# A change to a kernel

A Trainium2 kernel in Tile. Each change is traced through the code before it is run; then its result is given, and at the end why.

## The inputs

From the reference program:

~~~python
kernel_name = 'mk_xattn_ffn_d1_seqx_r2_b9cb98'
~~~

The reference program's inputs, by name, type and shape:

~~~text
x: float32 [16, 512, 512]
ctx_1024: float32 [16, 120, 512]
L0_xattn_Wq: float32 [512, 512]
L0_xattn_Wk: float32 [512, 512]
L0_xattn_Wv: float32 [512, 512]
L0_xattn_Wo: float32 [512, 512]
L0_ffn_w_gate: float32 [1536, 512]
L0_ffn_w_up: float32 [1536, 512]
L0_ffn_w_down: float32 [512, 1536]
~~~

## The kernel

This version passes the check below. Parts that the changes do not touch are left out, as marked.

~~~python
import math
from contextlib import ExitStack
import concourse.bass as bass
import concourse.tile as tile
from concourse import bass_isa, mybir
from concourse.bass import ts
from concourse._compat import with_exitstack
F32 = mybir.dt.float32
F32R = mybir.dt.float32r
I32 = mybir.dt.int32
I16 = mybir.dt.int16
U16 = mybir.dt.uint16
# ... lines 13 to 15 left out
AX = mybir.AxisListType
PSUM = bass.MemoryType.PSUM
DRAM = bass.MemoryType.DRAM
P = 128
# ... lines 20 to 52 left out
):
    nc = tc.nc
    B, S, D = x.shape
    SK = cx.shape[1]
    FF = w_gate.shape[0]
    ND = D // P
    NF = FF // P
    NQ = S // P
    NG = NH // HG
    BC = 4
# ... lines 63 to 65 left out
    const = ctx.enter_context(tc.tile_pool(name="const", bufs=1))
# ... lines 67 to 73 left out
    max_x = const.tile([P, B * NQ], F32, name="max_x")
    xq_d = [dram.tile([P, NQ, ND, P], I16, name=f"xq_{b}") for b in range(B)]
    wg_d, wu_d, wd_d = (dram.tile([P, NF, 3, D], F32, name=f"w{k}_d") for k in "gud")
    x1_d = [dram.tile([NQ, P, D], F32, name=f"x1_{b}") for b in range(B)]
    g_d, u_d, p_d = (dram.tile([B, P, 2, NF, S // 2], F32, name=f"{n}_d") for n in "gup")
# ... lines 79 to 82 left out
    def inverse_std(pool, var, rstd, nm):
        ve, r0, h = (
            pool.tile([P, NQ], F32, tag=f"ln_{k}", name=f"{k}_{nm}")[:, : var.shape[1]]
# ... lines 86 to 93 left out
    class WeightBlock:
        def __init__(self, pool, bank, w, o, keep, nm):
            self.pool, self.bank, self.w, self.o, self.keep = pool, bank, w, o, keep
            self.nm, self.tag, self.I = f"{nm}_{o}", nm, w.shape[1]
        def load(self):
            self.wt = self.pool.tile(
                [P, self.I], F32, tag=f"raw_{self.tag}", name=f"wt_{self.nm}", bufs=1
            )
            nc.sync.dma_start(self.wt, self.w[ts(self.o, P), :])
        def quantize(self):
            pool, I, tag, nm = self.pool, self.I, self.tag, self.nm
            nb = I // WBLOCK
            wb = self.wt.rearrange("p (n k) -> p n k", k=WBLOCK)
            s = pool.tile([P, nb], F32, tag=f"s_{tag}", name=f"ws_{nm}", bufs=1)
            nc.vector.tensor_reduce(s, wb, AX.X, ALU.max, apply_absolute_value=True)
            nc.vector.tensor_scalar(s, s, 1.0 / 7.0, SCALE_MIN, ALU.mult, ALU.max)
            r = pool.tile([P, nb], F32, tag=f"r_{tag}", name=f"wr_{nm}", bufs=1)
            nc.vector.reciprocal(r, s)
            q = pool.tile([P, I], I16, tag=f"q_{tag}", name=f"wq_{nm}", bufs=1)
            qb = q.rearrange("p (n k) -> p n k", k=WBLOCK)
            nc.vector.tensor_tensor(
                qb, wb, r.unsqueeze(2).to_broadcast([P, nb, WBLOCK]), ALU.mult
            )
            nc.vector.tensor_scalar(q, q, 7.0, -8.0, ALU.min, ALU.max)
            nc.vector.tensor_tensor(
                wb, qb, s.unsqueeze(2).to_broadcast([P, nb, WBLOCK]), ALU.mult
            )
        def turn(self, c):
            tp = self.bank(f"tp_{self.nm}_{c}")
            for i in range(4):
                nc.tensor.transpose(tp[:, ts(i, P)], self.wt[:, ts(4 * c + i, P)], ident)
            def rest():
                hf = self.wt[:, ts(c, 512)]
                hi = hf.bitcast(I32)
                lo, mix = (
                    self.pool.tile([P, 512], F32, tag=f"rot_{k}", name=f"w{k}_{self.nm}_{c}", bufs=2)
                    for k in "ta"
                )
                nc.vector.tensor_scalar(hi, tp.bitcast(I32), HI_BITS, None, ALU.bitwise_and)
                nc.vector.tensor_tensor(lo, tp, hf, ALU.subtract)
                nc.scalar.mul(lo, lo, SPLIT)
                nc.gpsimd.tensor_tensor(mix, lo, hf, ALU.subtract)
                for k, t in enumerate((mix, lo, hf)):
                    self.keep(c, k, t)
            return rest
    with ExitStack() as at:
        wpool = at.enter_context(tc.tile_pool(name="at_w", bufs=1))
        p2 = at.enter_context(tc.tile_pool(name="at_2", bufs=2))
        at.enter_context(tc.manual_schedule(engines={ENG.PE, ENG.DVE, ENG.Activation}))
# ... lines 143 to 151 left out
        def transposed(src, rows, dst, nm):
            n = src.shape[1] // P
            tp = bank(f"tp_{nm}").rearrange("p (n r) -> p n r", r=P)
            for i in range(n):
                nc.tensor.transpose(tp[:, i, :rows], src[:, ts(i, P)], ident[:rows, :rows])
            nc.scalar.copy(dst, tp[:, :n, :rows])
# ... lines 158 to 170 left out
        class Keys:
            def __init__(self, c):
                self.c = c
                self.cT = p2.tile([P, ND, SKC], F32, tag="cT", name=f"cT_{c}", bufs=1)
                self.vt = p2.tile([SK, BC, D], F32, tag="vt", name=f"vt_{c}")
                self.kT = p2.tile([P, NG, BC, P], F32, tag="kT", name=f"kT_{c}")
                if c == 0:
                    self.ct = p2.tile([SK, BC, D], F32, tag="vt", name="ct_0")
                    for i in range(BC):
                        nc.sync.dma_start(self.ct[:, i, :], cx[i])
                self.parts = [
                    (f, i) for f in (self.context, self.value, self.key) for i in range(BC)
                ]
            def go_on(self, n):
                for _ in range(n):
                    if self.parts:
                        f, i = self.parts.pop(0)
                        f(i)
            def context(self, i):
                if self.c == 0:
                    ct = self.ct[:, i, :]
                else:
                    ct = p2.tile([SK, D], F32, tag="ct", name=f"ct_{self.c}_{i}")
                    nc.sync.dma_start(ct, cx[self.c * BC + i])
                transposed(ct, SK, self.cT[:, :, ts(i, SK)], f"c_{self.c}_{i}")
            def value(self, i):
                ps = bank(f"vp_{self.c}_{i}")
                for d in range(ND):
                    nc.tensor.matmul(
                        ps[:SK], lhsT=self.cT[:, d, ts(i, SK)], rhs=wv_sb[:, d, :],
# ... lines 201 to 203 left out
            def key(self, g):
                ps = bank(f"kp_{self.c}_{g}")[:, :SKC]
                for d in range(ND):
                    nc.tensor.matmul(
                        ps, lhsT=wk_sb[:, d, ts(g, P)], rhs=self.cT[:, d, :],
                        start=(d == 0), stop=(d == ND - 1),
                    )
                bc = lambda t: t.unsqueeze(1).to_broadcast([P, BC, SK])
                rotate(self.kT[:, g, :, :SK], ps, bc(cos_k), bc(sin_k), f"k_{self.c}_{g}")
                nc.gpsimd.tensor_copy(self.kT[:, g, :, SK:], self.kT[:, g, :, : P - SK])
        class Element:
            def __init__(self, b):
                self.b = b
                self.xt = p2.tile([P, NQ, D], F32, tag="xt", name=f"xt_{b}", bufs=4)
                nc.sync.dma_start(self.xt, x[b].rearrange("(q p) d -> p q d", p=P))
# ... lines 219 to 236 stand in the diff
                for d in range(ND):
                    nc.tensor.matmul(
                        ps, lhsT=wq_sb[:, d, ts(g, P)], rhs=self.xnT[:, d, :],
                        start=(d == 0), stop=(d == ND - 1),
                    )
                def rest():
                    qT = p2.tile([P, S], F32, tag="qT", name=f"qT_{nm}", bufs=5)
                    rotate(qT, ps, cos_q, sin_q, f"q_{nm}")
                    self.qs.append(qT)
                return rest
# ... lines 247 to 250 left out
            def scores(self, g, kT):
                b, qT = self.b, self.qs[g]
                self.st = [
                    ps_st.tile([P, 2, S], F32, tag="st", name=f"st_{b}_{g}_{i}") for i in range(2)
                ]
                for h in range(HG):
                    nc.tensor.matmul(
                        self.st[h // 2][:, h % 2, :], lhsT=kT[ts(h, DK), g, b % BC, :],
                        rhs=qT[ts(h, DK), :], start=True, stop=True, skip_group_check=True,
                    )
                self.mt = mts[(b * NG + g) % 2]
                for i in range(2):
                    nc.vector.tensor_reduce(
                        self.mt[:, 2 * i : 2 * i + 2, :NB],
                        self.st[i].rearrange("p h (c j) -> p h c j", j=DK),
                        AX.X, ALU.max, apply_transpose=True,
                    )
            def maxima(self, g):
                nm = f"{self.b}_{g}"
                tp = bank(f"tm_{nm}")[:, :P]
                nc.tensor.transpose(tp, self.mt.rearrange("p h c -> p (h c)"), ident)
                mx = p2.tile([P, DK], F32, tag="mx", name=f"mx_{nm}")
                nc.vector.tensor_reduce(
                    mx, tp.rearrange("p (a i) -> p i a", i=DK), AX.X, ALU.max
                )
                t = p2.tile([P, NB, DK], F32, tag="nm", name=f"nm_{nm}", bufs=1)
                nc.vector.tensor_tensor(
                    t, mx.unsqueeze(1).to_broadcast([P, NB, DK]),
                    nrow[:, :NB].unsqueeze(2).to_broadcast([P, NB, DK]), ALU.mult,
                )
                self.nm = t.rearrange("p c i -> p (c i)")
            def exponentials(self, g):
                for h in range(HG):
                    nc.tensor.matmul(
                        self.st[h // 2][:, h % 2, :], lhsT=ones[ts(h, DK), :],
                        rhs=self.nm[ts(h, DK), :],
                        start=False, stop=True, skip_group_check=True,
                    )
                self.e[g] = []
                for i in range(2):
                    e = p2.tile([SK, 2, S], F32, tag="e", name=f"e_{self.b}_{g}_{i}", bufs=4)
                    nc.scalar.activation(e, self.st[i][:SK], AF.Exp)
                    self.e[g].append(e)
            def values(self, g, vt):
                b, e = self.b, self.e.pop(g)
                pv = bank(f"pv_{b}_{g}")
                for h in range(HG):
                    nc.tensor.matmul(
                        pv[ts(h, DK), :], lhsT=vt[:, b % BC, ts(g * HG + h, DK)],
                        rhs=e[h // 2][:, h % 2, :], start=True, stop=True,
                    )
                for h in range(HG):
                    nc.tensor.matmul(
                        self.sm[ts(h, DK), :], lhsT=sel[:SK, g, :], rhs=e[h // 2][:, h % 2, :],
# ... lines 305 to 311 left out
            def divide(self, g, part=slice(0, S)):
                n = part.stop - part.start
                ps = bank(f"rp_{self.b}_{g}_{part.start}")[:, :n]
# ... lines 315 to 319 left out
            def output(self, q):
                ps = bank(f"op_{self.b}_{q}")
                for g in range(NG):
                    nc.tensor.matmul(
                        ps, lhsT=self.ao[:, g, ts(q, P)], rhs=wo_sb[:, g, :],
                        start=(g == 0), stop=(g == NG - 1),
                    )
                def rest():
                    b, x1 = self.b, self.xt[:, q, :]
                    nc.vector.tensor_tensor(x1, ps, x1, ALU.add)
                    row_stats(p2, x1, ln_mv[:, b, q, :], f"f_{b}_{q}")
                return rest
            def inverse(self, q=slice(0, NQ)):
                b = self.b
                inverse_std(p2, ln_mv[:, b, q, 1], ln_rstd[:, b, q], f"f_{b}_{q.start}")
# ... lines 335 to 350 stand in the diff
        el = {0: Element(0)}
        wk_sb = load_weight(wk, "wk_sb")
        cos_q = wpool.tile([P, S], F32, name="cos_q")
        sin_q = wpool.tile([P, S], F32, name="sin_q")
# ... lines 355 to 357 left out
        el[1] = Element(1)
# ... lines 359 to 364 left out
        nc.vector.tensor_reduce(sign, swap, AX.X, ALU.add, negate=True)
# ... lines 366 to 369 left out
        nc.vector.tensor_reduce(
            row, ident.rearrange("p (h r) -> p r h", r=DK), AX.X, ALU.add
# ... lines 372 to 380 left out
        for h in range(HG):
            nc.vector.memset(rep[ts(h, DK), :, ts(h, DK)], 1.0)
# ... lines 383 to 394 left out
        def gate_weight(o):
            return WeightBlock(
                p2, bank, w_gate, o, lambda c, k, t: nc.sync.dma_start(wg_d[:, o, k, :], t), "wg"
            )
        first = [ahead.tile([P, 2, D], F32, tag="a", name=f"first_{i}") for i in range(2)]
        def first_tokens(q):
            t = first[q // 2][:, q % 2, :]
            nc.sync.dma_start(t, x1_d[0][q])
            nc.gpsimd.tensor_scalar(
                t, t, ln_mv[:, 0, q, 0:1], ln_rstd[:, 0, q : q + 1], ALU.subtract, ALU.mult
            )
            transposed(t, P, t.rearrange("p (d t) -> p d t", t=P), f"first_{q}")
        for q in range(NQ):
            el[0].stats(q)
# ... lines 409 to 462 stand in the diff
                    for i in range(NG):
                        old.divide(i)
# ... lines 465 to 491 stand in the diff
        last.reciprocals(halves[0])
        for g in range(NG):
            last.divide(g, halves[0])
# ... lines 495 to 500 stand in the diff
        for q in range(NQ):
            rest()
            last.inverse(slice(q, q + 1))
# ... lines 504 to 512 stand in the diff
    ff = ctx.enter_context(tc.tile_pool(name="ff", bufs=1))
    ps_tp = ctx.enter_context(tc.tile_pool(name="psf_tp", bufs=2, space=PSUM))
    max_g = small.tile([P, NCH], F32, name="max_g")
    top_g = small.tile([P, NCH], F32, name="top_g")
# ... lines 517 to 519 left out
    size = dict(apply_absolute_value=True)
    def bank(nm):
        return ps_tp.tile([P, 512], F32, tag="tp", name=nm)
    def over_all(parts, nm):
        n = len(parts)
        m = small.tile([P, n], F32, name=f"part_{nm}")
        for i, t in enumerate(parts):
            nc.vector.tensor_reduce(m[:, i : i + 1], t, AX.X, ALU.max)
        line = bank(f"line_{nm}")
        nc.tensor.transpose(line[:n, :P], m, ident)
        m1 = small.tile([n, 1], F32, name=f"one_{nm}")
        nc.vector.tensor_reduce(m1, line[:n, :P], AX.X, ALU.max)
# ... lines 532 to 545 left out
    class Pieces:
        def __init__(self, pool, tag, shape, bufs, nm):
            self.mix, self.lo, self.hi = (
                pool.tile(shape, F32R, tag=f"{tag}{k}", name=f"{tag}{k}_{nm}", bufs=bufs)
                for k in ("m", "l", "h")
            )
        def all(self):
# ... lines 553 to 564 stand in the diff
        nc.vector.tensor_tensor(
            as_runs(p.lo, q), q, as_runs(p.hi, q).bitcast(F32), ALU.subtract
        )
        nc.vector.scalar_tensor_tensor(
# ... lines 569 to 573 left out
    def sums(ps, j, n, ks, lhs, rhs):
        for k in ks:
# ... lines 576 to 582 left out
    halves = lambda t: t.rearrange("p f (h t) -> p h f t", t=H)
    part = lambda t, b, f: t[b, :, :, 2 * f : 2 * f + 2, :]
    with ExitStack() as gu:
# ... lines 586 to 589 left out
        class Tokens:
            def __init__(self, b, nm):
                self.b, self.nm, self.p = b, f"{nm}_{b}", []
                self.q = xpool.tile([P, NQ, ND, P], I16, tag="xq", name=f"xq_{self.nm}", bufs=2)
            def high(self, engine=nc.vector):
                d = len(self.p)
                self.p.append(Pieces(xpool, "x", [P, S], 8, f"{self.nm}_{d}"))
                split_high(self.p[d], self.q[:, :, d, :], engine)
            def low(self):
                d = len(self.p) - 1
                split_low(self.p[d], self.q[:, :, d, :])
            def split(self):
                self.high()
                self.low()
        class Chunk:
            def __init__(self, w, x, b, f):
                self.w, self.x, self.b, self.f = w, x, b, f
                self.nm = f"{w.nm}_{b}_{f}"
            def begin(self):
                self.ps = ps_mm.tile([P, 2, S], F32, tag="mm", name=f"mm_{self.nm}")
                lhs = lambda j, d: self.w.made[2 * self.f + j][0][:, ts(d, P)]
# ... lines 611 to 616 left out
            def divide(self):
                nc.scalar.mul(self.ps, self.ps, MIXED)
            def rest(self):
# ... lines 620 to 626 stand in the diff
                self.t = xpool.tile([P, 2, 2, H], F32, tag="t", name=f"t_{self.nm}", bufs=4)
                nc.scalar.copy(self.t, halves(self.ps))
                nc.sync.dma_start(part(dst, self.b, self.f), self.t)
            def largest(self, maxes, **how):
                i = self.b * N2 + self.f
                nc.vector.tensor_reduce(maxes[:, i : i + 1], self.t, AX.XYZ, ALU.max, **how)
        wprep = tc.tile_pool(name="ff_wp", bufs=1)
        wp = wprep.__enter__()
# ... lines 635 to 641 stand in the diff
        for i, t in enumerate(first):
            nc.vector.tensor_scalar(
                xs[0].q[:, 2 * i : 2 * i + 2], t.rearrange("p q (d t) -> p q d t", t=P),
                r_x, None, ALU.mult,
            )
        def load(b):
            xs[b] = Tokens(b, "g")
            xs[b].x1 = wp.tile([P, NQ, D], F32, tag="x1t", name=f"x1t_{b}", bufs=1)
            nc.sync.dma_start(xs[b].x1, x1_d[b].rearrange("q p d -> p q d"))
        def normalize(b):
            for q in range(NQ):
                nc.gpsimd.tensor_scalar(
                    xs[b].x1[:, q, :], xs[b].x1[:, q, :],
                    ln_mv[:, b, q, 0:1], ln_rstd[:, b, q : q + 1], ALU.subtract, ALU.mult,
                )
        def quantize(b):
            xi = wp.tile([P, NQ * D], I16, tag="xi", name=f"xi_{b}")
            nc.scalar.activation(
                xi, xs[b].x1.rearrange("p q d -> p (q d)"), AF.Copy, scale=r_x
            )
            nc.sync.dma_start_transpose(xs[b].q.rearrange("p q d t -> p (q d) t"), xi)
            nc.sync.dma_start(xq_d[b], xs[b].q)
        def up_weight(o):
            keep = lambda c, k, t: nc.sync.dma_start(wu_d[:, o, k, :], t)
            w = WeightBlock(wp, bank, w_up, o, keep, "wu")
            rest = []
            return [
                w.load, w.quantize, lambda: rest.append(w.turn(0)), lambda: rest.pop()()
            ]
        def down_weight(o):
            keep = lambda c, k, t: nc.sync.dma_start(
                wd_d[:, 4 * c : 4 * c + 4, k, ts(o, P)], t.rearrange("p (i q) -> p i q", q=P)
            )
            w = WeightBlock(wp, bank, w_down, o, keep, "wd")
            rest = []
            def turn(c):
                if rest:
                    rest.pop()()
                if c < NF // 4:
                    rest.append(w.turn(c))
            return [w.load, w.quantize, *(lambda c=c: turn(c) for c in range(NF // 4 + 1))]
        for d in range(ND):
            xs[0].high(nc.vector if d < 2 else nc.gpsimd)
# ... lines 685 to 691 stand in the diff
        chunks = [Chunk(wg, b, b, f) for b in range(B) for f in range(N2)]
        chunks += [Chunk(wu, b, b, f) for b in order for f in range(N2)]
        xu = {}
        turns = []
        def tokens_of(i):
            b = chunks[i].b
            return xs[b] if i < NCH or b in order[:2] else xu[b]
        def step(i, before=None, middle=None, after=None):
            nxt = chunks[i + 1] if i + 1 < len(chunks) else None
            if nxt:
                nxt.x = tokens_of(i + 1)
                nxt.begin()
# ... lines 704 to 707 left out
            if nxt:
                nxt.divide()
            if middle:
                middle()
            chunks[i].rest()
            if after:
                after()
        chunks[0].x = xs[0]
# ... lines 716 to 718 left out
        for b in range(B):
            for f in range(N2):
                i = b * N2 + f
                def middle():
                    if f == (0 if b else 2) and b + 1 < B:
                        quantize(b + 1)
                def after():
                    if i > 0:
                        chunks[i - 1].largest(max_g, **size)
# ... lines 728 to 734 stand in the diff
                        normalize(b + 2)
                    if f == 0 and 1 <= b <= NF:
                        ups.extend(up_weight(b - 1))
                    if f == 3 and b % 3 == 2 and b < NF:
                        downs.extend(down_weight(b // 3))
                    for jobs in (downs, ups):
# ... lines 741 to 747 stand in the diff
        by_half = rows.rearrange("p (b h f) -> p b h f", b=B, h=2)
        ap = gu.enter_context(tc.tile_pool(name="ff_act", bufs=2))
        class Gate:
            def __init__(self, g, n, nm):
                self.g, self.n, self.nm = g, n, nm
            def sigmoid(self):
                self.q = ap.tile([P, self.n], I16, tag=f"gq{self.n}", name=f"gq_{self.nm}")
# ... lines 755 to 768 left out
        def gate_load(k):
            if k < NCH:
                c = gate_order[k]
                gt = ap.tile([P, 2, 2, H], F32, tag="gt", name=f"gt_{k}", bufs=6)
                nc.sync.dma_start(gt, part(g_d, c.b, c.f))
                gates[k] = Gate(flat(gt), 2 * S, f"{k}")
                gates[k].tile = gt
# ... lines 776 to 779 left out
        def gate_product(k):
            c, g = gate_order[k], gates[k]
            g.po = ap.tile([P, 2, 2, H], F32, tag="po", name=f"po_{k}")
            nc.gpsimd.tensor_tensor(flat(g.po), flat(g.tile), flat(c.t), ALU.mult)
        def gate_rows(k):
            c = gate_order[k]
            nc.vector.tensor_reduce(
                by_half[:, c.b, :, c.f], gates.pop(k).po, AX.XY, ALU.max, **size
            )
        sig, lag = [], 2
        for k in range(NCH):
            if k in (NCH - 5, NCH - 2):
                lag -= 1
                sig.append([k - lag - 1, k - lag])
            else:
                sig.append([k - lag] if k >= lag else [])
        times = [[]] + sig
        sig.append([])
# ... lines 798 to 806 left out
        R = 2 * H
        NR = NF * S // R
        multiplied, reduced = [], []
        for k in range(NCH):
# ... lines 811 to 814 left out
                    gates[j].sigmoid()
            def middle():
                for j in sig[k]:
# ... lines 818 to 824 stand in the diff
                    b = order[n + 2]
# ... lines 826 to 832 stand in the diff
            for j in times[k]:
                gate_times(j)
            while multiplied:
                gate_rows(multiplied.pop(0))
            step(i, before, middle, None)
            for j in times[k]:
                gate_product(j)
                multiplied.append(j)
            if k == 0:
                chunks[NCH - 1].largest(max_g, **size)
                chunks[NCH - 1].largest(top_g)
            else:
                chunks[i - 1].largest(max_u, **size)
# ... lines 846 to 849 left out
            if k == 3:
# ... lines 851 to 854 left out
                top.times()
                scales_of_p()
                low = small.tile([P, 1], F32, name="low")
# ... lines 858 to 871 stand in the diff
        while len(multiplied) > 1:
            gate_rows(multiplied.pop(0))
        chunks[-1].largest(max_u, **size)
        m_u = over_all([max_u], "u")
        gate_rows(multiplied.pop(0))
        best = small.tile([P, 8], F32, name="best")
        nc.vector.max(best, rows)
        at = small.tile([P, 8], mybir.dt.uint32, name="at")
        nc.vector.max_index(at, best, rows)
        here = small.tile([P, 1], F32, name="here")
        nc.vector.tensor_copy(here, at[:, 0:1])
        elem = small.tile([P, 1], I32, name="elem")
        nc.vector.tensor_scalar(
            elem, here, -(NR - 1) / 2.0, 1.0 / NR, ALU.add, ALU.mult
        )
        nc.vector.scalar_tensor_tensor(
            out=here, in0=elem, scalar=float((P - 1) * NR), in1=here, op0=ALU.mult, op1=ALU.add
        )
        row = small.tile([P, 1], mybir.dt.uint32, name="row")
        nc.vector.tensor_tensor(row, here, first_row, ALU.add)
        got = []
        for k, src in (("p", p_d), ("u", u_d)):
            t = small.tile([P, R], F32, name=f"row_{k}")
            nc.gpsimd.indirect_dma_start(
                out=t, out_offset=None,
                in_=src.rearrange("b p h (k f) t -> (b p h k) (f t)", f=2),
                in_offset=bass.IndirectOffsetOnAxis(ap=row[:, 0:1], axis=0),
            )
            got.append(t)
        s_u, r_u = scale_of(m_u, s_xw, "u")
        nc.vector.tensor_tensor(r_u, r_u, s_xw, ALU.mult)
    with ExitStack() as dn:
        dp = dn.enter_context(tc.tile_pool(name="dn", bufs=2))
# ... lines 905 to 910 left out
        def scales_of_o():
            nc.vector.tensor_tensor(s_pu, s_p, s_u, ALU.mult)
            s, r = scale_of(m_o, s_pu, "o")
# ... lines 914 to 920 stand in the diff
            po = ahead.tile([P, n], F32, tag="a", name=f"po_{nm}")
# ... lines 922 to 933 stand in the diff
            def __init__(self, b, h):
                self.b, self.h, self.nm = b, h, f"d_{b}_{h}"
                self.q, self.o = {}, {}
            def tiles(self):
                self.p = [Pieces(dp, "o", [P, 2, H], 12, f"{self.nm}_{i}") for i in range(NF // 2)]
# ... lines 939 to 946 stand in the diff
                self.q[g] = [
# ... lines 948 to 954 stand in the diff
                    op0=ALU.mult, op1=ALU.mult,
                )
                self.o[g] = oq
            def high(self, g, engine):
                for j in range(2):
                    split_high(
                        self.p[2 * g + j], self.o[g][:, 2 * j : 2 * j + 2, :], engine
                    )
            def low(self, g):
                for j in range(2):
                    split_low(self.p[2 * g + j], self.o[g][:, 2 * j : 2 * j + 2, :])
            def matmuls(self, j, k, f):
                nc.tensor.matmul(
                    self.ps[j], lhsT=self.p[f // 2].all()[k][:, f % 2, ts(j, P)],
                    rhs=wd.made[f][k], start=(k == 0 and f == 0),
                    stop=(k != 1 and f == NF - 1), skip_group_check=True,
                )
            def sums(self, j, ks):
                for k in ks:
                    for f in range(NF):
# ... lines 975 to 977 left out
            def load(self):
                self.x1 = ahead.tile([P, 2, D], F32, tag="a", name=f"x1_{self.nm}")
                nc.sync.dma_start(
                    self.x1,
                    x1_d[self.b][2 * self.h : 2 * self.h + 2].rearrange("q p d -> p q d"),
                )
            def finish(self):
# ... lines 985 to 989 left out
                nc.sync.dma_start(
                    out[self.b, ts(self.h, H), :].rearrange("(q p) d -> p q d", p=P), self.x1,
                )
        us = [Unit(b, h) for b, h in units]
        def first_pieces():
            u = us[0]
# ... lines 996 to 1002 stand in the diff
            if n == 0:
                for f in range(NF):
                    for j in range(2):
                        u.matmuls(j, 0, f)
# ... lines 1007 to 1014 stand in the diff
            u.divide(0)
            if n > 0:
                u.sums(1, (0,))
            if nxt:
                nxt.cast(1)
                nxt.product(1)
                nxt.high(1, nc.gpsimd)
            u.divide(1)
            u.sums(0, (1, 2))
            if n > 0:
                us[n - 1].finish()
            if nxt:
                nxt.cast(2)
                nxt.low(0)
                nxt.product(2)
                nxt.high(2, nc.gpsimd)
            u.sums(1, (1, 2))
            if nxt:
                nxt.low(1)
                nxt.low(2)
        def first_unit():
            scales_of_o()
            first_pieces()
            unit(0)
# ... lines 1039 to 1044 stand in the diff
                u.tiles()
            pq, uq = (quantized(t, r, R, k, "best") for t, r, k in zip(got, (r_p, r_u), "pu"))
            m2 = small.tile([P, 2], F32, name="m2")
            largest_product(pq, uq, R, m2[:, 0:1], "best")
# ... lines 1049 to 1061 stand in the diff
            for i, unit_f in enumerate(every):
                p, _ = factors(*unit_f)
                nc.vector.tensor_reduce(max_p[:, i : i + 1], p, AX.X, ALU.max, **size)
            nc.vector.tensor_copy(m_p, over_all([max_p], "all_p"))
            scales_of_p()
            max_o = small.tile([P, len(every)], F32, name="max_o")
            for i, unit_f in enumerate(every):
                nm = f"all_{i}"
                q = [
                    quantized(t, r, 4 * H, k, nm)
                    for t, r, k in zip(factors(*unit_f), (r_p, r_u), "pu")
                ]
                largest_product(*q, 4 * H, max_o[:, i : i + 1], nm)
# ... lines 1075 to 1081 stand in the diff
            for n in range(1, len(us)):
                if n + 1 < len(us):
                    us[n + 1].tiles()
                us[n].load()
                unit(n)
            us[-1].finish()
# ... lines 1088 to 1104 left out
def kernel(**inputs):
# ... lines 1106 to 1114 left out
    for name, a in given.items():
        a = _np.ascontiguousarray(a)
        arrays[f"in_{name}_dram"] = a
        args.append(nc.dram_tensor(f"in_{name}_dram", a.shape, _mybir.dt.from_np(a.dtype), kind="ExternalInput").ap())
    for i, (shape, dtype) in enumerate(_OUTS):
        dt = _mybir.dt.from_np(_np.dtype(dtype))
        args.append(nc.dram_tensor(f"out_{i}_dram", shape, dt, kind="ExternalOutput").ap())
# ... lines 1122 to 1126 left out
~~~

## The check

Each version is built for the chip and then run in the instruction-level simulator with its race detector on. The run must end, and the outputs must be finite and agree with the reference within bounds. A version can fail by a data race, a semaphore race, a deadlock, NaN or inf, wrong values, a read of memory that it has not written, or a refusal by the build. The simulator fills memory that was never written with NaN and refuses most reads of bytes that still belong to an earlier tile. Tile gives a tile its slot at its first write; tiles of one tag take their slots in the order in which the code first writes them, while other ready work may be reordered; a deadlock over slots is found when the kernel is built.

## Change 1, to the kernel above

~~~diff
--- before.py
+++ after.py
@@ -219,18 +219,20 @@
                 self.mv = p2.tile([P, NQ, 2], F32, tag="mv", name=f"mv_{b}")
                 self.rstd = p2.tile([P, NQ], F32, tag="rstd", name=f"rstd_{b}")
                 self.xnT = p2.tile([P, ND, S], F32, tag="xnT", name=f"xnT_{b}")
-                self.qs = []
+                self.qs, self.xn = [], {}
             def stats(self, q):
                 row_stats(p2, self.xt[:, q, :], self.mv[:, q, :], f"a_{self.b}_{q}")
                 if q == NQ - 1:
                     inverse_std(p2, self.mv[:, :, 1], self.rstd, f"a_{self.b}")
-            def turn(self, q, engine=nc.gpsimd):
+            def normalize(self, q, engine=nc.gpsimd):
                 xn = p2.tile([P, D], F32, tag="xn", name=f"xn_{self.b}_{q}", bufs=3)
                 engine.tensor_scalar(
                     xn, self.xt[:, q, :], self.mv[:, q, 0:1], self.rstd[:, q : q + 1],
                     ALU.subtract, ALU.mult,
                 )
-                transposed(xn, P, self.xnT[:, :, ts(q, P)], f"x_{self.b}_{q}")
+                self.xn[q] = xn
+            def turn(self, q):
+                transposed(self.xn.pop(q), P, self.xnT[:, :, ts(q, P)], f"x_{self.b}_{q}")
             def query(self, g):
                 nm = f"{self.b}_{g}"
                 ps = bank(f"qp_{nm}")
@@ -335,16 +337,19 @@
             def end(self):
                 b = self.b
                 nc.sync.dma_start(x1_d[b].rearrange("q p d -> p q d"), self.xt)
-            def largest(self, q, engine=nc.gpsimd):
+            def end_normalize(self, q, engine=nc.gpsimd):
                 b = self.b
                 xn = p2.tile([P, D], F32, tag="xn", name=f"xn1_{b}_{q}", bufs=3)
                 engine.tensor_scalar(
                     xn, self.xt[:, q, :], ln_mv[:, b, q, 0:1], ln_rstd[:, b, q : q + 1],
                     ALU.subtract, ALU.mult,
                 )
-                i = b * NQ + q
+                self.xn[q] = xn
+            def largest(self, q):
+                i = self.b * NQ + q
                 nc.vector.tensor_reduce(
-                    max_x[:, i : i + 1], xn, AX.X, ALU.max, apply_absolute_value=True
+                    max_x[:, i : i + 1], self.xn.pop(q), AX.X, ALU.max,
+                    apply_absolute_value=True,
                 )
         keys = {0: Keys(0)}
         wv_sb = load_weight(wv, "wv_sb")
@@ -409,54 +414,66 @@
         keys[0].go_on(2 * BC)
         tables()
         for q in range(NQ):
-            el[0].turn(q, nc.vector)
+            el[0].normalize(q, nc.vector)
+            el[0].turn(q)
         for q in range(NQ):
             el[1].stats(q)
         keys[0].go_on(BC)
         for g in range(NG):
             rest = el[0].query(g)
-            el[1].turn(g, nc.vector)
+            el[1].normalize(g, nc.vector)
+            el[1].turn(g)
             rest()
         for b in range(B):
             here, nxt, old, older = (el.get(b + i) for i in (0, 1, -1, -2))
             if b + 2 < B:
                 el[b + 2] = Element(b + 2)
             new = el.get(b + 2)
+            weight = gate_weight(b - 1) if 1 <= b <= NF else None
             if b % BC == 1 and b // BC + 1 < B // BC:
                 keys[b // BC + 1] = Keys(b // BC + 1)
             kvs = keys.get(b // BC + 1)
             for g in range(NG):
-                if here and g == 0:
+                if g == 0:
                     here.attend()
-                if here:
-                    here.scores(g, keys[b // BC].kT)
+                here.scores(g, keys[b // BC].kT)
                 rest = []
                 if g < 3:
                     if nxt:
                         rest.append(nxt.query((0, 2, 3)[g]))
                 elif old:
                     rest.append(old.output(2))
-                if here:
-                    here.maxima(g)
+                here.maxima(g)
                 for f in rest:
                     f()
-                if g > 0 and here:
+                if g > 0:
                     here.values(g - 1, keys[b // BC].vt)
-                if g == 0 and old:
+                elif old:
                     old.values(NG - 1, keys[(b - 1) // BC].vt)
-                if here:
-                    here.exponentials(g)
-                if g == 0 and 1 <= b <= NF:
-                    w = gate_weight(b - 1)
-                    w.load()
+                here.exponentials(g)
+                if weight and g == 1:
+                    weight.load()
+                if weight and g == 3:
+                    weight.quantize()
+                if older and g in (1, 2):
+                    for q in (2 * g - 2, 2 * g - 1):
+                        older.largest(q)
+                if older and g < 2:
+                    for q in (2 * g, 2 * g + 1):
+                        older.end_normalize(q)
+                if new and g in (1, 2):
+                    for q in (2 * g - 2, 2 * g - 1):
+                        new.stats(q)
+                if new and g == 2:
+                    for q in range(3):
+                        new.normalize(q)
+                if b == B - 1:
+                    first_tokens(g)
                 if g == 0:
                     if old:
                         old.reciprocals()
                     if nxt:
                         nxt.query(1)()
-                if g == (0 if b < B - 1 else 3) and older:
-                    for q in range(NQ):
-                        older.largest(q)
                 if g < 2 and kvs:
                     kvs.go_on(2)
                 if g == 1 and old:
@@ -465,27 +482,24 @@
                 if g == 2 and old:
                     for q in range(2):
                         old.output(q)()
-                if g == 2 and 1 <= b <= NF:
-                    w.quantize()
-                if g in (1, 2) and new:
-                    for i in range(2):
-                        new.stats(2 * (g - 1) + i)
-                if b == B - 1:
-                    first_tokens(g)
                 if g == 3:
+                    if new:
+                        new.turn(0)
+                        new.normalize(3)
                     if old:
                         old.output(3)()
                         old.end()
                         old.inverse()
-                    if 1 <= b <= NF:
-                        rest_w = w.turn(0)
                     if new:
-                        new.turn(0)
-                    if 1 <= b <= NF:
-                        rest_w()
+                        new.turn(1)
+                    if weight:
+                        rest = weight.turn(0)
                     if new:
-                        for q in range(1, NQ):
-                            new.turn(q)
+                        new.turn(2)
+                    if weight:
+                        rest()
+                    if new:
+                        new.turn(3)
         old, last = el[B - 2], el[B - 1]
         halves = [slice(i * S // 2, (i + 1) * S // 2) for i in range(2)]
         last.values(NG - 1, keys[(B - 1) // BC].vt)
@@ -495,6 +509,7 @@
         last.reciprocals(halves[1])
         rest = last.output(0)
         for q in range(NQ):
+            old.end_normalize(q)
             old.largest(q)
         for g in range(NG):
             last.divide(g, halves[1])
@@ -504,9 +519,11 @@
             if q < NQ - 1:
                 rest = last.output(q + 1)
             if q > 0:
-                last.largest(q - 1, nc.vector)
+                last.end_normalize(q - 1, nc.vector)
+                last.largest(q - 1)
         last.end()
-        last.largest(NQ - 1, nc.vector)
+        last.end_normalize(NQ - 1, nc.vector)
+        last.largest(NQ - 1)
     H = S // 2
     N2 = NF // 2
     small = ctx.enter_context(tc.tile_pool(name="small", bufs=1))
@@ -553,12 +570,14 @@
             return (self.mix, self.lo, self.hi)
     class Weights:
         def __init__(self, w_d, nm):
-            self.w_d, self.nm, self.made = w_d, nm, []
-        def load(self, n=1):
-            for f in range(len(self.made), min(len(self.made) + n, NF)):
-                t = ff.tile([P, 3, 512], F32R, tag="w", name=f"{self.nm}_{f}", bufs=13)
-                nc.sync.dma_start(t.bitcast(F32), self.w_d[:, f, :, :])
-                self.made.append([t[:, k, :] for k in range(3)])
+            self.w_d, self.nm, self.made = w_d, nm, {}
+        def load(self, fs, ks=(0, 1, 2)):
+            for f in fs:
+                p = self.made.setdefault(f, {})
+                for k in ks:
+                    t = ff.tile([P, 512], F32R, tag=f"w{k}", name=f"{self.nm}_{f}_{k}", bufs=13)
+                    nc.sync.dma_start(t.bitcast(F32), self.w_d[:, f, k, :])
+                    p[k] = t
     def split_high(p, q, engine=nc.vector):
         engine.tensor_scalar(as_runs(p.hi, q), q, TO_256, TO_256, ALU.add, ALU.subtract)
     def split_low(p, q):
@@ -620,7 +639,7 @@
                 for j in range(2):
                     sums(
                         self.ps, j, ND, (1, 2),
-                        lambda j, d: [p[:, ts(d, P)] for p in self.w.made[2 * self.f + j]],
+                        lambda j, d: {k: p[:, ts(d, P)] for k, p in self.w.made[2 * self.f + j].items()},
                         lambda j, d: self.x.p[d].all(),
                     )
             def out(self, dst):
@@ -635,7 +654,9 @@
         wg = Weights(wg_d, "wg")
         wu = Weights(wu_d, "wu")
         wd = Weights(wd_d, "wd")
-        wg.load(4)
+        wg.load((0, 1), (0,))
+        wg.load((0, 1), (1, 2))
+        wg.load((2, 3))
         s_x, r_x = scale_of(over_all([max_x], "x"), 1.0, "x")
         s_xw = small.tile([P, 1], F32, name="s_xw")
         xs = {0: Tokens(0, "g")}
@@ -685,7 +706,7 @@
             xs[0].low()
         load(1)
         normalize(1)
-        wg.load(NF - 4)
+        wg.load(range(4, NF))
         nc.sync.dma_start(xq_d[0], xs[0].q)
         nc.vector.tensor_scalar(s_xw, s_x, WHOLE, None, ALU.mult)
         order = [B - 1, B - 2, *range(B - 2)]
@@ -728,7 +749,8 @@
                         chunks[i - 1].largest(top_g)
                     for _ in range((f in (3, 4)) * 2 if b == 0 else f in range(1, 5)):
                         if b + 1 < B:
-                            xs[b + 1].split()
+                            xs[b + 1].high(nc.gpsimd if b else nc.vector)
+                            xs[b + 1].low()
                     if f == 2 and b + 2 < B:
                         load(b + 2)
                     if f == 4 and b + 2 < B:
@@ -741,7 +763,7 @@
                         if jobs:
                             jobs.pop(0)()
                     if b == B - 1:
-                        wu.load(1 if f == 0 else 2)
+                        wu.load((0,) if f == 0 else (2 * f - 1, 2 * f))
                 if b == B - 1 and f == 0:
                     wprep.__exit__(None, None, None)
                 step(i, None, middle, after)
@@ -818,7 +840,7 @@
                     gates[j].sigmoid2()
             def after():
                 if k == 0:
-                    wu.load(1)
+                    wu.load((NF - 1,))
                 if splits:
                     xu[order[n + 1]].low()
                 if n + 2 < B and f == ND:
@@ -826,7 +848,7 @@
                     xu[b] = Tokens(b, "u")
                     nc.sync.dma_start(xu[b].q, xq_d[b])
                 if n == B - 1:
-                    wd.load(1 if f == 0 else 2)
+                    wd.load((0,) if f == 0 else (2 * f - 1, 2 * f), (0,))
             splits = 1 <= n < B - 1 and f < ND
             if splits:
                 xu[order[n + 1]].high(nc.gpsimd)
@@ -858,14 +880,15 @@
                 nc.vector.tensor_scalar(low, m_p, P_LEAST * U16_ONE, None, ALU.is_lt)
                 nc.gpsimd.iota(first_i, pattern=[[0, 1]], base=0, channel_multiplier=NF)
                 nc.vector.tensor_copy(first_row, first_i)
-            after()
             if k == 0:
                 gate_load(0)
-            gate_load(k + 1)
+                gate_load(1)
+            gate_load(k + 2)
+            after()
         for j in times[NCH]:
             gate_times(j)
         chunks[-1].out(u_d)
-        wd.load(NF)
+        wd.load((NF - 1,), (0,))
         for j in times[NCH]:
             gate_product(j)
             multiplied.append(j)
@@ -914,7 +937,7 @@
             nc.vector.tensor_tensor(r_o, r, s_pu, ALU.mult)
             nc.vector.tensor_scalar(s_ow, s, WHOLE, None, ALU.mult)
         def quantized(t, r, n, k, nm):
-            q = dp.tile([P, n], I16, tag=f"{k}q", name=f"{k}q_{nm}", bufs=3)
+            q = dp.tile([P, n], I16, tag=f"{k}q{n}", name=f"{k}q_{nm}", bufs=2 if n > R else 1)
             nc.scalar.activation(q, t, AF.Copy, scale=r)
             return q
         def largest_product(pq, uq, n, out, nm):
@@ -922,12 +945,15 @@
             nc.vector.tensor_tensor(po, pq, uq, ALU.mult)
             nc.vector.tensor_reduce(out, po, AX.X, ALU.max, **size)
         units = [(b, h) for b in range(B) for h in range(2)]
-        def factors(b, h, f):
+        def factors(b, h, f, more=""):
             out = []
             for k, src in (("p", p_d), ("u", u_d)):
-                out.append(dp.tile([P, 4 * H], F32, tag=k, name=f"{k}_{b}_{h}_{f}", bufs=2))
+                t = dp.tile(
+                    [P, 4 * H], F32, tag=k + more, name=f"{k}_{b}_{h}_{f}", bufs=1 if more else 2
+                )
+                out.append(t)
                 nc.sync.dma_start(
-                    out[-1], src[b, :, h, f : f + 4, :].rearrange("p f t -> p (f t)")
+                    t, src[b, :, h, f : f + 4, :].rearrange("p f t -> p (f t)")
                 )
             return out
         class Unit:
@@ -939,8 +965,8 @@
                 self.ps = [
                     ps_d.tile([P, D], F32, tag="dn", name=f"dn_{self.nm}_{j}") for j in range(2)
                 ]
-            def fetch(self, g):
-                self.q[g] = factors(self.b, self.h, 4 * g)
+            def fetch(self, g, more=""):
+                self.q[g] = factors(self.b, self.h, 4 * g, more)
             def cast(self, g):
                 p, u = self.q[g]
                 nm = f"{self.nm}_{g}"
@@ -948,7 +974,7 @@
                     quantized(t, r, 4 * H, k, nm) for t, r, k in ((p, r_p, "p"), (u, r_u, "u"))
                 ]
             def product(self, g):
-                oq = dp.tile([P, 4, H], I16, tag="oq", name=f"oq_{self.nm}_{g}", bufs=3)
+                oq = dp.tile([P, 4, H], I16, tag="oq", name=f"oq_{self.nm}_{g}", bufs=2)
                 pq, uq = self.q.pop(g)
                 nc.vector.scalar_tensor_tensor(
                     out=oq.rearrange("p f t -> p (f t)"), in0=pq, scalar=r_o, in1=uq,
@@ -996,7 +1022,11 @@
             for g in range(3):
                 u.product(g)
                 u.high(g, nc.gpsimd if g else nc.vector)
-                u.low(g)
+                if g == 0:
+                    u.cast(2)
+                else:
+                    u.low(g - 1)
+            u.low(2)
         def unit(n):
             u = us[n]
             nxt = us[n + 1] if n + 1 < len(us) else None
@@ -1007,8 +1037,8 @@
             else:
                 u.sums(0, (0,))
             if nxt:
-                for g in range(3):
-                    nxt.fetch(g)
+                for g in range(int(n == 1), 3):
+                    nxt.fetch(g, "" if g or n == 0 else "early")
                 nxt.cast(0)
                 nxt.product(0)
                 nxt.high(0, nc.gpsimd)
@@ -1039,6 +1069,7 @@
         with tc.manual_schedule(engines=engines):
             for g in range(3):
                 us[0].fetch(g)
+            wd.load(range(NF), (1, 2))
             for g in range(2):
                 us[0].cast(g)
             for u in us[:2]:
@@ -1049,13 +1080,13 @@
             nc.vector.tensor_scalar(m2[:, 1:2], best[:, 1:2], r_u, r_p, ALU.mult, ALU.mult)
             nc.vector.tensor_scalar(m2[:, 1:2], m2[:, 1:2], OVER, OVER_ALL, ALU.mult, ALU.add)
             m2a = over_all([m2[:, 0:1], m2[:, 1:2]], "o")
-            us[0].cast(2)
             nc.vector.tensor_copy(m_o, m2a[:, 0:1])
-            first_unit()
             unsure = small.tile([P, 1], F32, name="unsure")
             nc.vector.tensor_tensor(unsure, m2a[:, 1:2], m2a[:, 0:1], ALU.is_ge)
             again = small.tile([P, 1], I32, name="again")
             nc.vector.tensor_tensor(again, unsure, low, ALU.max)
+            first_unit()
+            us[2].fetch(0, "early")
         with tc.If(nc.values_load(again[0:1, 0:1], min_val=0, max_val=1)):
             every = [(b, h, f) for b, h in units for f in range(0, NF, 4)]
             max_p = small.tile([P, len(every)], F32, name="max_p")
@@ -1075,7 +1106,8 @@
             nc.vector.tensor_copy(m_o, over_all([max_o], "all_o"))
             for g in range(3):
                 us[0].fetch(g)
-                us[0].cast(g)
+                if g < 2:
+                    us[0].cast(g)
             first_unit()
         with tc.manual_schedule(engines=engines):
             us[0].load()
~~~

### Trace

1. Hunks in order.
- Element: `turn` splits into `normalize` and `turn`, with a dict `self.xn`; tag "xn" keeps bufs=3.
- `largest` splits into `end_normalize` and `largest`.
- Main loop over b: the `if here` guards go; weight load, stats, normalize, maxima and turns move; tags xn, xt (bufs=4), raw_wg and the PSUM banks.
- Tail after the loop: the split calls.
- Weights: one tag "w" of [P,3,512] becomes w0, w1, w2 of [P,512], 13 buffers each; `made` becomes a dict.
- `Chunk.rest`: the lhs becomes a dict. The wg loads are split; `high` goes to gpsimd for b>0; wu indices become explicit.
- Up phase: wd loads only k=0; gate loads run one further ahead.
- Down phase: quantized tags by size, oq 3 to 2, "early" p and u tags, cast(2) moved, `again` computed before `first_unit`.

2. Sizes. `range(3)` groups of four f give NF=12, so N2=6. S=512, H=256, R=512. `b % 3 == 2 and b < NF` calls four down weights, and B with BC=4 must exceed 12; B=16 fits.

3. Does removing `if here` matter? `for b in range(B)` always has el[b]: el[0] and el[1] precede the loop, and el[b+2] is made at b. The `elif old` runs only at g==0, as the old test did. Same work.

4. xn slots, middle trip b=5 (older=3, new=7).
- g=0: end_normalize 0 and 1 take two slots.
- g=1: `older.largest(q)` for 0 and 1 is written first and frees both; end_normalize 2 and 3 then fit.
- g=2: largest 2 and 3 free those; stats 2 and 3 finish with `inverse_std`; normalize 0, 1, 2 take three slots.
- g=3: `new.turn(0)` frees one before `new.normalize(3)`; turns 1, 2, 3 free the rest.

Every release stands ahead of the write that needs it. First trips b=0 and b=1 have no older. At b=15 there is no new, and only the older pairs run. In the tail, each `old.end_normalize(q)` is followed by its `largest`.

5. xt slots: Element(7) wants the slot of el[3], which ends with end_normalize(3) at g=1. Could DVE block? The order on DVE at g=1 is largest 0 and 1, then new.stats(0). gpsimd's end_normalize 2 and 3 need only the former, and the xt DMA then feeds the latter. No cycle on DVE.

6. Could the sync queue close a cycle at b=5? `kvs.go_on(2)` at g=0 needs ct DMAs, and PE waits on them before the g=1 scores. If the xt DMA sat in front of the ct DMAs while waiting for g=1 work on DVE, that would be a deadlock. However, `manual_schedule(engines={ENG.PE, ENG.DVE, ENG.Activation})` does not fix sync; the xt write gets its slot only once the release is scheduled, and ct uses another tag, so it goes ahead as ready work. This is the riskiest new ordering, since formerly the maxima stood ahead of go_on.

7. Is old.inverse before older.end_normalize? `old.inverse()` at g==3 of b-1 writes ln_rstd, read at g=0 of b. Yes. first_tokens reads only element 0's statistics, finished long before.

8. Gate weight: load at g==1, quantize then turn(0) at g==3, one WeightBlock per b. The next load into raw_wg (bufs=1) waits for the keep DMA of `hf` of the previous b. Between `rest = weight.turn(0)` and `rest()` stands one bank user, new.turn(2); before, one also stood there. `rest` is rebound to a closure only when weight exists, and `if weight: rest()` matches.

9. Weights: 3 × 13 × 2048 = 79872 bytes, as 13 × 6144 was. Coverage: wg takes (0,1) for k=0, then k=1,2, then (2,3), then 4..11. wu takes 0, then (1,2)..(9,10), then 11 at k==0. wd k=0 follows the same pattern with `wd.load((NF - 1,), (0,))`; k=1,2 come from `wd.load(range(NF), (1, 2))`. `made[f][k]` exists under each index before use. The reader in `sums` is left out, but `lhs` was a list in k order and is now keyed 0..2. Slot reuse: wu 1,2 at f=1 take wg 0,1, whose last reader was chunk f=0, already issued.

10. `xs[b + 1].high(nc.gpsimd ...)` reads I16 from SBUF and writes F32R in SBUF; no PSUM operand bars gpsimd, and `xs[0].high` already runs the same `split_high` on gpsimd in the passing kernel. Pieces has 8 buffers for two token sets of four, and xs[b-1] has finished by then.

11. gt slots: times[k] is [k-3] in the steady state, and products through k-3 precede `gate_load(k + 2)`. Live: k-2..k+2, five of six; near the end the lag only shrinks. gate_load(1) at k==0 reads an earlier chunk's g_d, and the DRAM tile dependence is tracked.

12. Down, unit 0. pq1024 has two slots: cast(0), cast(1); product(0) frees one before `u.cast(2)`. oq has two: product(2) reuses oq0 after `u.low(0)` at g=1. In unit(0) for us[1]: product(0) follows low(1) of us[0], product(1) follows low(2), product(2) follows `nxt.low(0)`. No slot cycle. The third fetch waits for cast(0), whose scales depend on no later sync DMA, so the wd loads behind it move.

13. early tiles: `us[2].fetch(0, "early")` before the If; unit(1) skips g=0 through `int(n == 1)`, and its cast(0) reads that tile. n=2 fetches us[3] into the single slot after us[2]'s cast in unit(1). Inside the If, `factors(*unit_f)` uses the default `more`, so nothing overwrites it. The data are raw p and u, independent of the rescaling. In the If, cast(2) comes from first_pieces after fetch(2). `again` reads m2a and low, both written earlier.

14. Space in the down phase: w 79872, Pieces 36 × 2048 = 73728, p and u 16384, early 8192, pq and uq 8192 + 2048, oq 4096: 192512 bytes. The earlier version had 16384 for p and u, 12288 for casts, 6144 for oq: 188416. Growth is 4096. The row tiles add 4096. The buffers of `ahead` and several const tiles are in left-out lines, so no total forms; with two `ahead` buffers (8192) the sum is 204800 against about 212992, leaving 8192 for small tiles. A third buffer would bring it close.

15. Weighing: no access lacks its writer, and no slot order closes a loop. Residual risks are the space of step 14 and the sync order of step 6. The riskiest new access is us[2].cast(0) on the early tile across the If, closed by `us[2].fetch(0, "early")`. The forecast is a pass.

Verdict before the run: it passes the check (chance of passing: 82 in 100).

### Result

The version passed the check. It also gave the right result on a Trainium2 chip.

## Why change 1 passed

A near version deadlocked:

~~~text
DeadlockException: Deadlock detected!
Tile p_0_0_0_15069 (needed by I-15067, BassTileConditionalBlock from kernel.py::1087) is waiting for a slot of tag 'p' of pool 'dn' (bufs=3); only 1 of that tag's slots is held (by p_1_0_0_15048), but this control-flow block can't start until as many are free as its body uses.
If the tiles on a line above must be live at the same time, raise bufs= for their tag or give some of them another tag.
  line 1151, in kernel: with _tile.TileContext(nc) as tc:
~~~

From that version to this one:

~~~diff
--- before.py
+++ after.py
@@ -946,10 +946,13 @@
             nc.vector.tensor_reduce(out, po, AX.X, ALU.max, **size)
         units = [(b, h) for b in range(B) for h in range(2)]
-        def factors(b, h, f):
+        def factors(b, h, f, more=""):
             out = []
             for k, src in (("p", p_d), ("u", u_d)):
-                out.append(dp.tile([P, 4 * H], F32, tag=k, name=f"{k}_{b}_{h}_{f}", bufs=3))
+                t = dp.tile(
+                    [P, 4 * H], F32, tag=k + more, name=f"{k}_{b}_{h}_{f}", bufs=1 if more else 2
+                )
+                out.append(t)
                 nc.sync.dma_start(
-                    out[-1], src[b, :, h, f : f + 4, :].rearrange("p f t -> p (f t)")
+                    t, src[b, :, h, f : f + 4, :].rearrange("p f t -> p (f t)")
                 )
             return out
@@ -963,6 +966,6 @@
                     ps_d.tile([P, D], F32, tag="dn", name=f"dn_{self.nm}_{j}") for j in range(2)
                 ]
-            def fetch(self, g):
-                self.q[g] = factors(self.b, self.h, 4 * g)
+            def fetch(self, g, more=""):
+                self.q[g] = factors(self.b, self.h, 4 * g, more)
             def cast(self, g):
                 p, u = self.q[g]
@@ -1035,6 +1038,6 @@
                 u.sums(0, (0,))
             if nxt:
-                for g in range(n == 1, 3):
-                    nxt.fetch(g)
+                for g in range(int(n == 1), 3):
+                    nxt.fetch(g, "" if g or n == 0 else "early")
                 nxt.cast(0)
                 nxt.product(0)
@@ -1084,5 +1087,5 @@
             nc.vector.tensor_tensor(again, unsure, low, ALU.max)
             first_unit()
-            us[2].fetch(0)
+            us[2].fetch(0, "early")
         with tc.If(nc.values_load(again[0:1, 0:1], min_val=0, max_val=1)):
             every = [(b, h, f) for b, h in units for f in range(0, NF, 4)]
~~~

The easiest place to break is the tile fetched before the conditional block and read after it. `us[2].fetch(0, "early")` writes a p and a u tile. Their reader is `nxt.cast(0)` in `unit(1)`, after the `tc.If`.

The block's body calls `factors(*unit_f)` and `us[0].fetch(g)`, and `first_unit()` fetches us[1] with `"" if g or n == 0 else "early"`. All of these take the plain tags "p" and "u". As the message puts it for tag "p", this control-flow block can't start until as many of that tag's slots are free as its body uses.

In the near version `us[2].fetch(0)` took one of three "p" slots. The message shows that slot held by p_1_0_0, that is b=1, h=0, f=0, or us[2]. The block waits for the slot, and the cast that would free it comes after the block. Tag "u" likely had the same cycle; the message names only "p".

Here `tag=k + more` puts the early pair under tags the body never uses, with `bufs=1 if more else 2`. Both plain slots can then be free when the block starts. `range(int(n == 1), 3)` keeps `unit(1)` from fetching the tile again, and `unit(2)` reuses the early slot only after us[2]'s cast.

The trace in hindsight. Step 13 decided it, but only in part. It found the early tile that lives across the If and the separate tag, yet argued that "nothing overwrites it". The near version broke on free slots at the block's start, a condition the trace never tested. Step 15's "no slot order closes a loop" is therefore right without that check.

The recounts hold: 192512 bytes against 188416 before, and five live gt tiles of six. Steps 6 and 14 rested on the scheduler's freedom or on left-out lines. The pass settles the space doubt of step 14 and the sync order of step 6 for this build.

To carry over. When a change prefetches a tile before a Tile conditional block and reads it only after, check that enough slots of its tag stay free for the block's body, callees included, or give the tile another tag, since the block waits for the slots its body needs.
